# A change to a kernel

A Trainium2 kernel in raw Bass. Each change is traced through the code before it is run; then its result is given, and at the end why.

## The inputs

From the reference program:

~~~python
kernel_name = 'mk_gnn_preln_d2_gnn_r8_333e82'
~~~

The reference program's inputs, by name, type and shape:

~~~text
x: float32 [12500, 64]
src: int32 [412500]
dst: int32 [412500]
edge_attr_64: float32 [412500, 64]
L0_gnn_W1: float32 [64, 64]
L0_gnn_b1: float32 [64]
L0_gnn_W2: float32 [64, 64]
L0_gnn_b2: float32 [64]
L0_gnn_G1: float32 [64, 64]
L0_gnn_g1: float32 [64]
L0_gnn_G2: float32 [64, 64]
L0_gnn_g2: float32 [64]
L1_gnn_Ws: float32 [64, 4, 16]
L1_gnn_bs: float32 [4, 16]
L1_gnn_Wr: float32 [64, 4, 16]
L1_gnn_br: float32 [4, 16]
L1_gnn_aw: float32 [16]
L1_gnn_ab: float32 [1]
~~~

## The kernel

This version passes the check below. Parts that the changes do not touch are left out, as marked.

~~~python
import concourse.bass as bass
from concourse import mybir
from contextlib import ExitStack
f32 = mybir.dt.float32
bf16 = mybir.dt.bfloat16
i32 = mybir.dt.int32
ALU = mybir.AluOpType
ACT = mybir.ActivationFunctionType
AX = mybir.AxisListType.X
P = 128
N = 12500
F = 64
E = 412500
H = 4
HD = F // H
T = 4
CH = -(-E // (T * P))
RUN = CH * T
LAST = (E - (P - 1) * RUN) // T
E2 = E // 2
# ... lines 21 to 23 left out
NBLK = -(-E2 // BLK)
PAD_P = 86
PAD = (P * RUN - E) // PAD_P * F
NP, NJ = P, 98
NN = NP * NJ
# ... lines 29 to 32 left out
Q = 3
# ... lines 34 to 36 left out
TA, B = 24, 3
CA = -(-RUN // TA)
# ... lines 39 to 54 stand in the diff
    eng.wait_ge(sem, value)
class Order:
    def __init__(self, eng, sem, base=0):
        self.eng, self.sem, self.base, self.n = eng, sem, base, 0
# ... lines 59 to 62 left out
def edge_mlp(nc, R, A, D):
    with ExitStack() as ctx:
        def sb(name, shape, dt=f32):
            return ctx.enter_context(nc.sbuf_tensor(name, shape, dt))
        def ps(name, shape):
            return ctx.enter_context(nc.psum_tensor(name, shape, f32))
        def sem(name):
            return ctx.enter_context(nc.semaphore(name))
        dsti = sb("dsti", [P, RUN], i32)
        near = sb("near", [P, 2], i32)
        mid = sb("mid", [P, 2], i32)
        mlow = sb("mlow", [P, 1], i32)
        keep16 = R["keep16"]
        nidi = sb("nidi", [P, NC], i32)
        nid = sb("nid", [P, NC])
        pidi = sb("pidi", [P, 1], i32)
        pid = sb("pid", [P, 1])
        sample = sb("sample", [S1, S2], i32)
        samples = sb("samples_tile", [P, S1], i32)
# ... lines 82 to 93 left out
        block1 = sb("block1", [P, Q], i32)
        block2 = sb("block2", [P, Q], i32)
        less = sb("less", [P, Q])
        nodes2 = sb("nodes2", [P, Q, S2], i32)
        nodes3 = sb("nodes3", [P, Q, S3], i32)
        upto = sb("upto", [P, NC])
        before = sb("before", [P, NJ])
# ... lines 101 to 103 left out
        b2 = sb("b2", [P, 1])
# ... lines 105 to 109 left out
        padded = sem("padded")
# ... lines 111 to 134 left out
        stored = [sem(f"stored{b}") for b in range(2)]
        turn = sem("turn")
        pe_turn = sem("pe_turn")
        sp_turn = sem("sp_turn")
# ... lines 139 to 151 left out
        NI = (NBLK - 2) // 4
# ... lines 153 to 161 left out
        def column(ap):
# ... lines 163 to 165 left out
        def _(sp):
            one = dict(allow_slow_non_contiguous=True)
            def load(c, b):
                sp.dma_start(edges[b][:, :].unsqueeze(1), edges_d[:, bass.ds(c, 1), :]).then_inc(loaded[b], 16)
            def load_keep(c, b):
                for s in range(2):
                    sp.dma_start(keepb[b][s * F:(s + 1) * F, :], keep_d[s][bass.ds(c, 1), :].to_broadcast([F, BLK])).then_inc(keep_in[b], 16)
            def store(c, b):
                for k in range(2):
                    sp.wait_ge(rows_ready[k], c + 1)
                for s in range(2):
                    sp.dma_start(sums_d[s][:, bass.ds(c, 1), :], rows[b][:, s, :, :].rearrange("p j f -> p (j f)").unsqueeze(1))\
                        .then_inc(stored[b], 16)
            def store_tail():
# ... lines 180 to 183 left out
                for s in range(2):
                    at = s * E2 + whole_rows
                    sp.dma_start(D["sums"][at:at + full * J, :].rearrange("(p j) f -> p (j f)", j=J),
                                 rows[b][0:full, s, :, :].rearrange("p j f -> p (j f)")).then_inc(stored[b], 16)
                    sp.dma_start(D["sums"][at + full * J:at + TAIL, :].rearrange("(p j) f -> p (j f)", j=rest),
                                 rows[b][full:full + 1, s, 0:rest, :].rearrange("p j f -> p (j f)")).then_inc(stored[b], 16)
            def step(c, m, first=False, last=False):
# ... lines 191 to 195 left out
                if not last or c + 3 < NBLK:
                    wait(sp, scanned, c)
                    sp.sem_inc(sp_turn, 1)
# ... lines 199 to 202 left out
            sp.wait_ge(padded, 2)
# ... lines 204 to 207 left out
            sp.dma_start(near[1:P, 0:1], dst_body[:, RUN - 1:RUN], **one).then_inc(dst_in, 16)
# ... lines 209 to 214 left out
            sp.dma_start(D["keep"][0:P * RUN].rearrange("(p k) -> p k", p=P), keep16[:, :]).then_inc(keep_out, 16)
            sp.dma_start(row(D["keep"][P * RUN:]), keep16[P - 1:P, RUN - BEYOND:RUN]).then_inc(keep_out, 16)
# ... lines 217 to 220 left out
            sp.dma_start(D["samples"], sample[:, :]).then_inc(sample_out, 16)
            sp.dma_start(D["firsts"].rearrange("(p a) -> p a", a=1), sample[:, 0:1], **one).then_inc(sample_out, 16)
            sp.wait_ge(sample_out, 32)
            sp.dma_start(samples[:, :], row(D["firsts"]).to_broadcast([P, S1])).then_inc(samples_in, 16)
            sp.wait_ge(zeros_ready, 1)
            sp.dma_start(D["sums"][E:P * RUN, :].rearrange("(p k) f -> p (k f)", p=PAD_P), zeros[0:PAD_P, :]).then_inc(pads_out, 16)
# ... lines 227 to 236 left out
            sp.wait_ge(stored[0], 16 * NBLK)
            sp.wait_ge(stored[1], 16 * NBLK + 32)
        @block.tensor
        def _(pe):
            def layer1(c, m, u, round):
# ... lines 242 to 244 left out
                wait(pe, hidden_ready, n - 1)
                pe.sem_inc(pe_turn, 1)
                for k in range(2):
                    units = slice(F * k, F * k + F)
                    for s in range(2):
                        feats = slice(F * s, F * s + F)
                        last = nc.tensor.matmul(h_ps[u][units, s, :], R["w1g1"][feats, units], edges[m][feats, half], start=True, stop=True)
                last.then_inc(h_ready, 1)
            def layer2(c, u):
                n = c * 2 + u
                pe.wait_ge(hidden_ready, n + 1)
                wait(pe, gated, n * 2)
                pe.sem_inc(pe_turn, 1)
# ... lines 258 to 264 left out
            def turn_rows(c, m, k):
                pe.wait_ge(scanned, c + 1)
                wait(pe, rows_ready[k], c)
                cols = sums[m][:, :].rearrange("p (e j) -> p j e", j=J)
                for j in range(4):
                    last = nc.tensor.transpose(tr_ps[:, k, j * P:(j + 1) * P], cols[:, 4 * k + j, :], R["ident"][:, :])
                last.then_inc(turned[k], 1)
# ... lines 272 to 293 left out
        def _(act):
            def hid(c, u):
                n = c * 2 + u
                act.wait_ge(h_ready, n + 1)
                wait(act, g_ready, n - 1)
                nc.scalar.activation(hidden[u][:, :, :], h_ps[u][:, :, :], ACT.Silu, bias=R["b1g1"][:, :]).then_inc(hidden_ready, 1)
            def outs(c, m, u):
                n, half = c * 2 + u, slice(u * HB, u * HB + HB)
                act.wait_ge(v_ready, n + 1)
                if u == 0:
                    wait(act, msg_ready, c - 3)
                nc.scalar.activation(value[m][:, half], v_ps[:, :], ACT.Silu, bias=b2[:, :]).then_inc(gated, 1)
                act.wait_ge(g_ready, n + 1)
                nc.scalar.activation(gate[m][:, half], g_ps[:, :], ACT.Tanh, scale=0.5, bias=g2[:, :]).then_inc(gated, 1)
            def to_rows(c, b, pair):
                act.wait_ge(turned[1], c + 1)
                wait(act, stored[b], pair * 32)
                nc.scalar.activation(rows[b][:, :, J // 2:J, :].rearrange("p s j f -> p j s f"),
                                     tr_ps[:, 1, :].rearrange("p (j s f) -> p j s f", s=2, f=F), ACT.Copy).then_inc(rows_ready[1], 1)
# ... lines 313 to 321 left out
            for k in range(2):
                rows_k = slice(F * k, F * k + F)
                act.dma_start(R["w1g1"][rows_k, 0:F], A["L0_gnn_W1"]).then_inc(weights_in, 16)
                act.dma_start(R["w1g1"][rows_k, F:2 * F], A["L0_gnn_G1"]).then_inc(weights_in, 16)
            act.dma_start(R["b1g1"][0:F, :], column(A["L0_gnn_b1"]), **slow).then_inc(weights_in, 16)
            act.dma_start(R["b1g1"][F:2 * F, :], column(A["L0_gnn_g1"]), **slow).then_inc(weights_in, 16)
            act.dma_start(R["w2g2"][0:F, :], A["L0_gnn_W2"]).then_inc(weights_in, 16)
            act.dma_start(R["w2g2"][F:2 * F, :], A["L0_gnn_G2"]).then_inc(weights_in, 16)
            for k in range(2):
                rows_k = slice(F * k, F * k + F)
                act.dma_start(b2[rows_k, :], column(A["L0_gnn_b2"]), **slow).then_inc(weights_in, 16)
                act.dma_start(g2[rows_k, :], column(A["L0_gnn_g2"]), **slow).then_inc(weights_in, 16)
            act.dma_start(R["wsr"][:, 0:F], A["L1_gnn_Ws"].rearrange("f h d -> f (h d)")).then_inc(later_in, 16)
            act.dma_start(R["wsr"][:, F:2 * F], A["L1_gnn_Wr"].rearrange("f h d -> f (h d)")).then_inc(later_in, 16)
            act.dma_start(R["bsr"][:, 0:F], row(A["L1_gnn_bs"].rearrange("h d -> (h d)")).to_broadcast([P, F])).then_inc(later_in, 16)
            act.dma_start(R["bsr"][:, F:2 * F], row(A["L1_gnn_br"].rearrange("h d -> (h d)")).to_broadcast([P, F])).then_inc(later_in, 16)
            for h in range(H):
                act.dma_start(R["aw"][:, h * HD:(h + 1) * HD], row(A["L1_gnn_aw"]).to_broadcast([P, HD])).then_inc(later_in, 16)
            act.dma_start(R["ab"][:, :], row(A["L1_gnn_ab"]).to_broadcast([P, 1])).then_inc(later_in, 16)
# ... lines 341 to 354 left out
        def _(dve):
            def product(c, m):
                dve.wait_ge(gated, 4 * (c + 1))
                wait(dve, scanned, c - 1)
                nc.vector.scalar_tensor_tensor(msg[m % 2][:, :], gate[m][:, :], 1.0, value[m][:, :], ALU.add, ALU.mult).then_inc(msg_ready, 1)
            def scan(c, m, round, first=False):
                dve.wait_ge(msg_ready, c + 1)
                wait(dve, scanned, c)
                dve.wait_ge(keep_in[m], round * 32 + 32)
                for k in range(2):
                    wait(dve, turned[k], c - 3)
                carry = 0.0 if first else sums[(m + 3) % 4][:, BLK - 1:BLK]
                nc.vector.tensor_tensor_scan(sums[m][:, :], keepb[m][:, :], msg[m % 2][:, :], carry, ALU.mult, ALU.add).then_inc(scanned, 1)
            def to_rows(c, b, pair, first=False):
                dve.wait_ge(turned[0], c + 1)
                if not first:
                    dve.wait_ge(stored[b], pair * 32)
                nc.vector.tensor_copy(rows[b][:, :, 0:J // 2, :].rearrange("p s j f -> p j s f"),
                                      tr_ps[:, 0, :].rearrange("p (j s f) -> p j s f", s=2, f=F)).then_inc(rows_ready[0], 1)
            def count(rows, counts, q, size, n):
                cols = bass.ds(q * Q, Q)
                node = nid[:, cols].unsqueeze(2).to_broadcast([P, Q, size])
                wait(dve, counted, n - 1)
                nc.vector.tensor_tensor(below[:, :, 0:size], rows, node, ALU.is_le).then_inc(below_ready, 1)
                dve.wait_ge(below_ready, n)
                nc.vector.tensor_reduce(counts[:, cols], below[:, :, 0:size], AX, ALU.add).then_inc(counted, 1)
                dve.wait_ge(counted, n)
            def find_first(q, n):
                dve.wait_ge(samples_in, 16)
                count(samples[:, :].unsqueeze(1).to_broadcast([P, Q, S1]), count1, q, S1, n)
                nc.vector.tensor_scalar(block1[:, :], count1[:, bass.ds(q * Q, Q)], -1.0, 0.0, ALU.add, ALU.max).then_inc(block1_known, 1)
            def find_second(q, n):
                dve.wait_ge(nodes2_in, q * (16 * Q) + 16 * Q)
                count(nodes2[:, :, :], count2, q, S2, n)
                wait(dve, block2_known, q)
                nc.vector.tensor_scalar(less[:, :], count2[:, bass.ds(q * Q, Q)], -1.0, 0.0, ALU.add, ALU.max).then_inc(less_ready, 1)
# ... lines 391 to 402 left out
            def body(i, n, first=False, second=False, third=False):
                early = isinstance(i, int) and i == 0
                for j in range(4):
                    step(i * 4 + (2 + j), (2 + j) % 4, i + j // 2, i * 2 + j // 2, second=early and j < 2)
                    search(i, j, first, second, third, n)
# ... lines 408 to 412 left out
            nc.vector.memset(near[:, :], -1).then_inc(padded, 1)
            nc.vector.memset(dsti[96:P, LAST * T:RUN], -1).then_inc(padded, 1)
# ... lines 415 to 422 left out
            nc.vector.tensor_tensor(keep16[:, 1:RUN], dsti[:, 1:RUN], dsti[:, 0:RUN - 1], ALU.is_equal).then_inc(keep16_ready, 1)
# ... lines 424 to 433 left out
            do(nc.vector.tensor_tensor(R["onward"][:, :], dsti[:, RUN - 1:RUN], near[:, 1:2], ALU.is_equal))
            do(nc.vector.tensor_tensor(R["whole"][:, :], dsti[:, 0:1], dsti[:, RUN - 1:RUN], ALU.is_equal))
            do(nc.vector.tensor_tensor(R["whole"][:, :], R["whole"][:, :], R["onward"][:, :], ALU.mult))
# ... lines 437 to 458 left out
            do(nc.vector.tensor_scalar(R["last"][:, :], late[:, :], float(E), None, ALU.add))
# ... lines 460 to 477 left out
            nc.vector.tensor_copy(R["half_state"][:, :], sums[(NBLK - 1) % 4][0:F, TAIL - 1:TAIL].to_broadcast([F, P])).then_inc(state_ready, 1)
# ... lines 479 to 484 left out
        def _(pool):
            def fetch(q, rows, table, ids, known, sem):
                pool.wait_ge(known, q + 1)
                pool.sem_inc(turn, 1)
                for k in range(Q):
                    pool.indirect_dma_start(out=rows[:, k, :], out_offset=None, in_=table,
                                            in_offset=bass.IndirectOffsetOnAxis(ap=ids[:, k:k + 1], axis=0)).then_inc(sem, 16)
# ... lines 492 to 503 left out
            fetch(NQ - 1, nodes3, blocks3, block2, block2_known, nodes3_in)
            pool.dma_start(R["base"][:, :, :].rearrange("p j f -> p (j f)"), A["x"]).then_inc(x_in, 16)
            pool.wait_ge(upto_ready, 1)
            pool.dma_start(before[1:P, :], upto[0:P - 1, 0:NJ]).then_inc(before_in, 16)
            pool.dma_start(before[0:1, 1:NJ], upto[P - 1:P, 0:NJ - 1]).then_inc(before_in, 16)
            pool.wait_ge(x_in, 16)
def update_nodes(nc, R, A, D, gathered0):
    with ExitStack() as ctx:
        def sb(name, shape, dt=f32):
            return ctx.enter_context(nc.sbuf_tensor(name, shape, dt))
        def ps(name, shape):
            return ctx.enter_context(nc.psum_tensor(name, shape, f32))
        def sem(name):
            return ctx.enter_context(nc.semaphore(name))
# ... lines 518 to 538 left out
        padded = sem("padded")
        src_in = sem("src_in")
        picks_in = sem("picks_in")
# ... lines 542 to 555 left out
        sums_d = D["sums"]
        s_tab = D["s_proj"].rearrange("(j p) f -> p j f", p=P)
        @block.sync
        def _(sp):
            sp.wait_ge(padded, 1)
            src = A["src"][0:(P - 1) * RUN].rearrange("(p k) -> p k", k=RUN)
            sp.dma_start(R["src"][0:112, :], src[0:112, :]).then_inc(src_in, 16)
# ... lines 563 to 582 stand in the diff
        def _(pool):
            for j in range(NJ):
                pool.indirect_dma_start(out=agg[:, j, :], out_offset=None, in_=sums_d[0:P * RUN, :],
                                        in_offset=bass.IndirectOffsetOnAxis(ap=R["last"][:, j:j + 1], axis=0)).then_inc(agg_in[j // JB], 16)
            for k in range(NS):
                pool.wait_ge(sr_ready, k + 1)
                for m in range(JB):
                    j = k * JB + m
                    pool.indirect_dma_start(out=sums_d, out_offset=bass.IndirectOffsetOnAxis(ap=R["start"][:, j:j + 1], axis=0),
# ... lines 592 to 594 left out
            for k in range(EARLY):
                pool.indirect_dma_start(out=R["se0"][:, k, :], out_offset=None, in_=D["s_proj"],
                                        in_offset=bass.IndirectOffsetOnAxis(ap=R["src"][:, k:k + 1], axis=0)).then_inc(gathered0, 16)
# ... lines 598 to 600 left out
        def _(pe):
            nc.tensor.matmul(half_ps[:, 0:F], R["half_state"][:, :], R["ident"][0:F, 0:F], start=True, stop=True).then_inc(half_in_ps, 1)
            for k in range(NS):
                pe.wait_ge(h_ready, k + 1)
                wait(pe, hT_ready, k * len(JQ))
                for j in range(JB):
                    last = nc.tensor.transpose(hT_ps[:, j // 4, (j % 4) * P:(j % 4 + 1) * P], hh[k % 2][:, j, :], R["ident"][:, :])
                last.then_inc(hT_in_ps, 1)
                pe.wait_ge(hT_ready, (k + 1) * len(JQ))
                wait(pe, sr_ready, k)
                for j in range(JB):
                    last = nc.tensor.matmul(pr_ps[:, j // 4, (j % 4) * P:(j % 4 + 1) * P], hT[:, j, :], R["wsr"][:, :], start=True, stop=True)
                last.then_inc(pr_in_ps, 1)
        @block.scalar
        def _(act):
# ... lines 616 to 629 left out
            for k in range(NS):
                act.wait_ge(hT_in_ps, k + 1)
                wait(act, pr_in_ps, k)
                for q, w in enumerate(JQ):
                    nc.scalar.activation(hT[:, 4 * q:4 * q + w, :], hT_ps[:, q, 0:w * P].rearrange("f (j n) -> f j n", n=P), ACT.Copy)\
# ... lines 635 to 638 left out
        def _(dve):
# ... lines 640 to 651 left out
            def scale(k):
# ... lines 653 to 655 left out
                wait(dve, hT_in_ps, k - 1)
                nc.vector.tensor_scalar(hh[k % 2][:, :, :], xc, 0.0, None, ALU.max).then_inc(h_ready, 1)
                dve.wait_ge(h_ready, k + 1)
            def project(k):
# ... lines 660 to 664 left out
                    do(nc.vector.tensor_tensor(sr[k % 2][:, 4 * q:4 * q + w, :], pr_ps[:, q, 0:w * P].rearrange("n (j c) -> n j c", c=P),
                                               R["bsr"][:, :].unsqueeze(1).to_broadcast([P, w, 2 * F]), ALU.add))
# ... lines 667 to 673 stand in the diff
            do(nc.vector.tensor_reduce(mean[:, :], x[:, :, :], AX, ALU.add))
            do(nc.vector.tensor_scalar(mean[:, :], mean[:, :], 1.0 / F, None, ALU.mult))
# ... lines 676 to 679 left out
            dve.sem_inc(var_x, 1)
# ... lines 681 to 686 left out
            column = dve.value_load(R["mcol"][0:1, 0:1], min_val=0, max_val=NJ - 1)
            dve.wait_ge(half_in_ps, 1)
            crossing = R["base"][:, bass.ds(column, 1), :]
# ... lines 690 to 697 left out
def attention(nc, R, A, D, gathered0):
    with ExitStack() as ctx:
        def sb(name, shape, dt=f32):
            return ctx.enter_context(nc.sbuf_tensor(name, shape, dt))
        def ps(name, shape):
            return ctx.enter_context(nc.psum_tensor(name, shape, f32))
        def sem(name):
            return ctx.enter_context(nc.semaphore(name))
        idx = [sb(f"idx{b}", [P, TA], i32) for b in range(B)]
        se = [R["se0"]] + [sb(f"se{b}", [P, TA, F]) for b in range(1, B)]
        rs = [sb(f"rs{b}", [P, TA, F]) for b in range(B)]
        rnew = sb("rnew", [P, F, TA])
        rlast = sb("rlast", [P, F])
        z = [sb(f"z{b}", [P, F, TA]) for b in range(B)]
        t1 = sb("t1", [P, F, TA])
        wse = sb("wse", [P, H, HE, TA])
        lg = sb("lg", [P, H, TA])
        lgb = sb("lgb", [P, H, TA])
        knegf = [sb(f"knegf{b}", [P, H, TA]) for b in range(B)]
        mx = [sb(f"mx{b}", [P, H, TA]) for b in range(B)]
        step = sb("step", [P, H * TA])
        exin = sb("exin", [P, H * TA])
        decin = sb("decin", [P, H * TA + H])
        dec = sb("dec", [P, H * TA + H])
        tmp = sb("tmp", [P, H, HE])
        nlast = sb("nlast", [P, H, HE])
        keep = sb("keepf", [P, RUN])
        keep0 = sb("keep0", [P, CA])
# ... lines 726 to 732 stand in the diff
        def rneg(w):
            return held_ps[:, 0:F * w].rearrange("p (f t) -> p f t", t=w)
# ... lines 735 to 737 left out
            return work_ps[:, 0:H * HE * w].rearrange("p (h e t) -> p h e t", h=H, e=HE)
        def ex_ps(w):
# ... lines 740 to 746 stand in the diff
        prepared = sem("prepared")
        idx_ready = sem("idx_ready")
        turn = sem("turn")
        sp_turn = sem("sp_turn")
        gathered = [gathered0] + [sem(f"agathered{b}") for b in range(1, B)]
        rs_in = [sem(f"rs_in{b}") for b in range(B)]
# ... lines 753 to 768 left out
        rows_ready = sem("rows_ready")
        state_out = sem("state_out")
# ... lines 771 to 779 stand in the diff
        def _(sp):
            def load(c, b):
                w = width(c)
                sp.dma_start(rs[b][:, 0:w, :].rearrange("p k f -> p (k f)"), rs_d[:, bass.ds(c * (TA * F), w * F)]).then_inc(rs_in[b], 16)
            def store(c, b):
                sp.wait_ge(rows_ready, (c + 1) * 2)
# ... lines 786 to 850 stand in the diff
                w = width(c)
                keep_c = keep[:, bass.ds(c * TA, w)]
                nc.scalar.activation(rneg(w), keep_c.unsqueeze(1).to_broadcast([P, F, w]), ACT.Copy).then_inc(keepf_ready, 1)
                nc.scalar.activation(narrow(knegf[b], w), keep_c.unsqueeze(1).to_broadcast([P, H, w]), ACT.Copy, bias=-BIG, scale=BIG)\
                    .then_inc(kneg_ready, 1)
            def index(c, b):
                w = width(c)
                nc.scalar.activation(idx[b][:, 0:w], R["src"][:, bass.ds(c * TA, w)], ACT.Copy).then_inc(idx_ready, 1)
            def tanh(c, b):
                w = width(c)
                act.wait_ge(z_ready, c + 1)
                wait(act, r_ready, c)
                nc.scalar.activation(narrow(t1, w), narrow(z[b], w), ACT.Tanh, scale=0.5).then_inc(mish_steps, 1)
            def mish_head(c, b):
                t = narrow(t1, width(c))
# ... lines 866 to 868 left out
                nc.scalar.activation(t, t, ACT.Ln, bias=1.0, scale=0.25).then_inc(mish_steps, 1)
            def mish_tail(c):
# ... lines 871 to 884 stand in the diff
                        act.wait_ge(z_ready, c + 2)
                    nc.scalar.activation(ex_bank[:, 0:H * w], exin[:, 0:H * w], ACT.Exp).then_inc(ex_ready, 1)
                    nc.scalar.activation(dec[:, 0:H * w + H], decin[:, 0:H * w + H], ACT.Exp).then_inc(dec_ready, 1)
                    act.wait_ge(dec_ready, c + 1)
# ... lines 889 to 929 stand in the diff
                dve.wait_ge(rnew_ready, c + 1)
                wait(dve, rlast_ready, c)
                nc.vector.scalar_tensor_tensor(new[:, :, 0], rs[b][:, 0, :], km1[:, bass.ds(c, 1)], rlast[:, :], ALU.mult, ALU.add)\
                    .then_inc(carried, 1)
                dve.wait_ge(carried, c + 1)
                nc.vector.tensor_tensor_scan(held_ps[:, 0:F * w], held_ps[:, 0:F * w], flat(new), 0.0, ALU.mult, ALU.add)\
                    .then_inc(held, 1)
# ... lines 937 to 953 stand in the diff
                    do = Order(dve, chain, c * STEP + PREP)
                    dve.wait_ge(r_ready, c + 1)
                    do(nc.vector.scalar_tensor_tensor(mish, mish, 0.5, narrow(z[b], w), ALU.subtract, ALU.mult))
                    do(nc.vector.tensor_tensor(mish, mish, R["aw"][:, :].unsqueeze(2).to_broadcast([P, F, w]), ALU.mult))
                    do(nc.vector.tensor_reduce(lgs, mish.rearrange("p (h d) t -> p h t d", h=H), AX, ALU.add))
                    do(nc.vector.tensor_scalar(lgs_b, lgs, R["ab"][:, :], None, ALU.add))
# ... lines 960 to 966 stand in the diff
                    do(nc.vector.tensor_tensor(fade, steps, flat(top), ALU.subtract))
                    do(nc.vector.scalar_tensor_tensor(decin[:, H * w:H * w + H], mx[before][:, :, TA - 1], kn0[:, bass.ds(c, 1)], top[:, :, 0],
                                                      ALU.add, ALU.subtract))
# ... lines 970 to 976 stand in the diff
                                            exs.unsqueeze(2).to_broadcast([P, H, HD, w]), ALU.mult).then_inc(se_used, 1)
                    dve.wait_ge(dec_ready, c + 1)
                    do(nc.vector.tensor_tensor(tmp[:, :, :], nlast[:, :, :], dec[:, H * w:H * w + H].unsqueeze(2).to_broadcast([P, H, HE]), ALU.mult))
                    dve.wait_ge(se_used, c + 1)
                    do(nc.vector.tensor_tensor(sums[:, :, :, 0], sums[:, :, :, 0], tmp[:, :, :], ALU.add))
                    dve.wait_ge(decf_ready, c + 1)
                    do(nc.vector.tensor_tensor_scan(work_ps[:, 0:H * HE * w], work_ps[:, 0:H * HE * w],
                                                    sums.rearrange("p h e t -> p (h e t)"), 0.0, ALU.mult, ALU.add))
                    do(nc.vector.tensor_copy(nlast[:, :, :], num(w)[:, :, :, w - 1]))
# ... lines 986 to 992 stand in the diff
            do(nc.vector.tensor_copy(keep0[:, :], keep[:, 0:RUN:TA]))
            do(nc.vector.tensor_scalar(km1[:, :], keep0[:, :], -1.0, None, ALU.add))
            do(nc.vector.tensor_scalar(kn0[:, :], km1[:, :], BIG, None, ALU.mult))
            do(nc.vector.memset(keep[:, 0:RUN:TA], 0.0))
# ... lines 997 to 999 left out
            do(nc.vector.memset(mx[B - 1][:, :, :], -BIG))
# ... lines 1001 to 1014 stand in the diff
def finish(nc, R, A, D, out, ABW=F + H):
    with ExitStack() as ctx:
        def sb(name, shape, dt=f32):
            return ctx.enter_context(nc.sbuf_tensor(name, shape, dt))
        def ps(name, shape):
            return ctx.enter_context(nc.psum_tensor(name, shape, f32))
        def sem(name):
            return ctx.enter_context(nc.semaphore(name))
# ... lines 1023 to 1047 left out
        gathered = [sem(f"fgathered{b}") for b in range(2)]
# ... lines 1049 to 1053 left out
        def _(sp):
            with sp.Fori(0, NS // 2) as i:
                for b in range(2):
                    sp.wait_ge(res_ready, i * 2 + b + 1)
                    sp.dma_start(out_v[:, bass.ds((i * 2 + b) * JB, JB), :], res[b][:, :, :]).then_inc(out_done[b], 16)
# ... lines 1059 to 1061 left out
        def _(pool):
            at = lambda ap: bass.IndirectOffsetOnAxis(ap=ap, axis=0)
            pool.indirect_dma_start(out=got[:, :], out_offset=None, in_=D["states"], in_offset=at(R["mend"][:, :])).then_inc(got_in, 16)
            pool.wait_ge(mended, 1)
            pool.indirect_dma_start(out=D["states"], out_offset=at(R["mend"][:, :]), in_=got[:, :], in_offset=None).then_inc(mended_out, 16)
            pool.wait_ge(mended_out, 16)
            for k in range(NS):
                wait(pool, taken, k - 1)
                for m in range(JB):
                    pool.indirect_dma_start(out=q[k % 2][:, m, :], out_offset=None, in_=D["states"],
                                            in_offset=at(R["end"][:, k * JB + m:k * JB + m + 1])).then_inc(gathered[k % 2], 16)
        @block.tensor
        def _(pe):
# ... lines 1075 to 1087 left out
        def _(act):
# ... lines 1089 to 1092 left out
        def _(dve):
# ... lines 1094 to 1100 left out
            nc.vector.tensor_scalar(drop[:, :], R["whole"][:, :].to_broadcast([P, H]), -1.0, BIG, ALU.add, ALU.mult).then_inc(pe_do[0], 1)
# ... lines 1102 to 1111 left out
            do(nc.vector.tensor_scalar(e[:, 0, :], e[:, 0, :], R["whole"][:, :], None, ALU.mult))
            do(nc.vector.tensor_scalar(e[:, 1, :], e[:, 1, :], R["onward"][:, :], None, ALU.mult))
# ... lines 1114 to 1129 left out
            for k in range(NS):
                b, cols = k % 2, slice(k * JB, (k + 1) * JB)
                dve.wait_ge(gathered[b], (k // 2 + 1) * 16 * JB)
# ... lines 1133 to 1135 left out
                wait(dve, out_done[b], k // 2 * 16)
# ... lines 1137 to 1141 left out
def gnn_program(nc, A, out):
    D = {
        "keep": nc.dram_tensor("keep", [E2 + NBLK * BLK], bf16).ap(),
        "samples": nc.dram_tensor("samples", [S1, S2], i32).ap(),
        "firsts": nc.dram_tensor("firsts", [S1], i32).ap(),
        "sums": nc.dram_tensor("sums", [P * RUN + NN, F], f32).ap(),
        "states": nc.dram_tensor("states", [P * RUN, ROW], f32).ap(),
        "s_proj": nc.dram_tensor("s_proj", [NN, F], f32).ap(),
    }
    with ExitStack() as ctx:
        shapes = {
            "base": ([NP, NJ, F], f32), "src": ([P, RUN], i32), "keep16": ([P, RUN], bf16), "ident": ([P, P], f32),
            "w1g1": ([P, 2 * F], f32), "w2g2": ([P, F], f32), "b1g1": ([P, 1], f32),
# ... lines 1155 to 1161 stand in the diff
        edge_mlp(nc, R, A, D)
        gathered0 = ctx.enter_context(nc.semaphore("agathered0"))
        update_nodes(nc, R, A, D, gathered0)
        attention(nc, R, A, D, gathered0)
        finish(nc, R, A, D, out)
_INS = ["x", "src", "dst", "edge_attr_64", "L0_gnn_W1", "L0_gnn_b1", "L0_gnn_W2", "L0_gnn_b2", "L0_gnn_G1", "L0_gnn_g1",
        "L0_gnn_G2", "L0_gnn_g2", "L1_gnn_Ws", "L1_gnn_bs", "L1_gnn_Wr", "L1_gnn_br", "L1_gnn_aw", "L1_gnn_ab"]
def kernel(**inputs):
# ... lines 1170 to 1174 left out
    for name in _INS:
# ... lines 1176 to 1181 left out
        args[name] = nc.dram_tensor(f"in_{name}", a.shape, mybir.dt.from_np(a.dtype), kind="ExternalInput").ap()
# ... lines 1183 to 1186 left out
~~~

## The check

Each version is built for the chip and then run in the instruction-level simulator with its race detector on. The run must end, and the outputs must be finite and agree with the reference within bounds. A version can fail by a data race, a semaphore race, a deadlock, NaN or inf, wrong values, a read of memory that it has not written, or a refusal by the build. The simulator fills memory that was never written with NaN and refuses most reads of bytes that still belong to an earlier tile.

## Change 1, to the kernel above

~~~diff
--- before.py
+++ after.py
@@ -39,16 +39,46 @@
 TL = RUN - (CA - 1) * TA
 EARLY = 8
 BEYOND = E2 + NBLK * BLK - P * RUN
-PICK, GANG, COLS = 1, 16, 1
-SPLIT = sum(((i * B + PICK + 1) * TA - COLS + n) + (P - 1) * RUN >= E for i in range(CA // B) for n in range(COLS)) // COLS
-SHARE = P
-PIECES = [(n, g) for n in range(COLS) for g in range(P // GANG) if n == 0 or g * GANG < SHARE]
+GANG = 16
+PATTERN = [(0, 1), (1, 0), (1, 2), (2, 1)]
+NPICK = len(PATTERN)
+ROUND = 3
+SB = (CA // B - 3) // ROUND
+PICKS = SB * NPICK + 2
 BIG = 1e30
 EPS = 1e-5
 def width(c):
     return TL if isinstance(c, int) and c == CA - 1 else TA
 def narrow(tile, w):
     return tile[:, :, :].rearrange("p a t -> p (a t)")[:, 0:tile.shape[1] * w].rearrange("p (a t) -> p a t", t=w)
+class Body:
+    def __init__(self, s, u):
+        if u >= ROUND:
+            s, u = s + 1, u - ROUND
+        self.s, self.u, self.i = s, u, s * ROUND + (u + 1)
+    def after(self, b):
+        return (Body(self.s, self.u + 1), b - B) if b >= B else (self, b)
+    def chunk(self, b):
+        return self.i * B + b
+    def picks(self, b):
+        if isinstance(self.s, int) and (self.s < 0 or self.chunk(b) == CA - 1):
+            return False
+        return (self.u, b) in PATTERN
+    def pick(self, b):
+        return self.s * NPICK + PATTERN.index((self.u, b))
+    def landed(self, b):
+        if isinstance(self.s, int) and self.s < 0:
+            return 16 * TA
+        every = sum(at[1] == b for at in PATTERN)
+        here = sum(at[1] == b and at[0] <= self.u for at in PATTERN)
+        if isinstance(self.s, int) and self.chunk(b) == CA - 1:
+            here += TA - TL - ((self.u, b) in PATTERN)
+        return self.s * (16 * (TA * ROUND - every)) + 16 * (TA * (self.u + 2) - here)
+FIRST, LAST_TWO = Body(-1, ROUND - 1), [Body(SB, 0), Body(SB, 1)]
+def column_of(m):
+    s, j = divmod(m, NPICK)
+    u, b = PATTERN[j]
+    return (Body(s, u).chunk(b) + 1) * TA - 1
 def wait(eng, sem, value):
     if isinstance(value, int) and value <= 0:
         return
@@ -563,20 +593,19 @@
             sp.dma_start(R["src"][112:P - 1, :], src[112:P - 1, :]).then_inc(src_in, 16)
             sp.dma_start(R["src"][P - 1:P, 0:LAST * T], A["src"][(P - 1) * RUN:E].rearrange("(a k) -> a k", a=1)).then_inc(src_in, 16)
             sp.wait_ge(padded, 2)
-            for i in range(CA // B):
-                for n in range(COLS):
-                    column = A["src"][(i * B + PICK + 1) * TA - COLS + n::RUN]
-                    even = column.shape[0] // GANG
-                    sp.dma_start(R["picks"][0:even, i, n, :], column[0:even * GANG].rearrange("(g q) -> g q", q=GANG), allow_slow_non_contiguous=True)\
-                        .then_inc(picks_in, 16)
-                    if column.shape[0] < P:
-                        sp.dma_start(R["picks"][even:even + 1, i, n, 0:GANG - 1], column[even * GANG:P - 1].rearrange("(g q) -> g q", g=1),
-                                     allow_slow_non_contiguous=True).then_inc(picks_in, 16)
+            for m in range(PICKS):
+                column = A["src"][column_of(m)::RUN]
+                even = column.shape[0] // GANG
+                sp.dma_start(R["picks"][0:even, m, :], column[0:even * GANG].rearrange("(g q) -> g q", q=GANG), allow_slow_non_contiguous=True)\
+                    .then_inc(picks_in, 16)
+                if column.shape[0] < P:
+                    sp.dma_start(R["picks"][even:even + 1, m, 0:GANG - 1], column[even * GANG:P - 1].rearrange("(g q) -> g q", g=1),
+                                 allow_slow_non_contiguous=True).then_inc(picks_in, 16)
             for k in range(NS):
                 sp.wait_ge(sr_ready, k + 1)
                 sp.dma_start(s_tab[:, k * JB:(k + 1) * JB, :], sr[k % 2][:, :, 0:F]).then_inc(tabled[k % 2], 16)
             sp.wait_ge(src_in, 48)
-            sp.wait_ge(picks_in, 16 * COLS * (CA // B + SPLIT))
+            sp.wait_ge(picks_in, 16 * (PICKS + sum(column_of(m) + (P - 1) * RUN >= E for m in range(PICKS))))
             for b in range(2):
                 sp.wait_ge(tabled[b], 16 * (NS // 2))
         @block.gpsimd
@@ -667,7 +696,7 @@
                 dve.sem_inc(sr_ready, 1)
             nc.vector.memset(epst[:, :], EPS).then_inc(eps_ready, 1)
             nc.vector.memset(R["src"][96:P, LAST * T:RUN], 0).then_inc(padded, 1)
-            nc.vector.memset(R["picks"][:, :, :, :], 0).then_inc(padded, 1)
+            nc.vector.memset(R["picks"][:, :, :], 0).then_inc(padded, 1)
             pairs = [slice(2 * JB * k, 2 * JB * (k + 1)) for k in range(NS // 2)]
             spread = lambda x: x.unsqueeze(2).to_broadcast([P, 2 * JB, F])
             x = R["base"]
@@ -726,7 +755,7 @@
         km1 = sb("km1", [P, CA])
         kn0 = sb("kn0", [P, CA])
         heads = sb("heads", [P, F])
-        fetched = sb("fetched", [P, COLS, F])
+        fetched = [sb(f"fetched{j}", [P, F]) for j in range(NPICK)]
         rows = [sb(f"arows{b}", [P, TA, ROW]) for b in range(B)]
         held_ps, work_ps = ps("held_ps", [P, 4 * 512]), ps("work_ps", [P, 4 * 512])
         ex_bank = held_ps[:, 3 * 512:3 * 512 + H * TA]
@@ -740,7 +769,7 @@
             return ex_bank[:, 0:H * w].rearrange("p (h t) -> p h t", h=H)
         def weighted(w):
             return wse[:, :, :, :].rearrange("p h e t -> p (h e t)")[:, 0:H * HE * w].rearrange("p (h e t) -> p h e t", h=H, e=HE)
-        fetched_in = sem("fetched_in")
+        fetched_in = [sem(f"fetched_in{j}") for j in range(NPICK)]
         placed = sem("placed")
         heads_in = sem("heads_in")
         heads_out = sem("heads_out")
@@ -771,9 +800,6 @@
         stored = [sem(f"astored{b}") for b in range(B)]
         block = ctx.enter_context(nc.Block())
         NI = CA // B
-        def landed(i, b):
-            columns = TA - COLS if b == PICK else TA
-            return i * (16 * columns) + 16 * TA - 16 * (TA - width(i * B + b))
         rs_d = D["sums"][0:P * RUN, :].rearrange("(p k) f -> p (k f)", p=P)
         st_d = D["states"][0:P * RUN, :].rearrange("(p k) f -> p (k f)", p=P)
         @block.sync
@@ -786,65 +812,73 @@
                 w = width(c)
                 sp.dma_start(st_d[:, bass.ds(c * (TA * ROW), w * ROW)], rows[b][:, 0:w, :].rearrange("p k f -> p (k f)")).then_inc(stored[b], 16)
             nodes = [sp.alloc_register(f"node{g}") for g in range(GANG)]
-            def fetch(i, pieces):
-                for n, g in pieces:
-                    first = g * GANG
-                    size = GANG if n == 0 else min(GANG, SHARE - first)
-                    sp.reg_load(nodes[0:size], R["picks"][g:g + 1, bass.ds(i, 1), n, 0:size].rearrange("a i q -> a (i q)"))
-                    for q in range(size):
+            def fetch(s, pieces):
+                for piece in pieces:
+                    ahead, j, g = piece // (NPICK * P // GANG), piece // (P // GANG) % NPICK, piece % (P // GANG)
+                    m = (s + ahead) * NPICK + j
+                    if g == 0 and not (isinstance(m, int) and m < NPICK):
+                        sp.wait_ge(placed, m + 1)
+                        sp.sem_inc(sp_turn, 1)
+                    sp.reg_load(nodes, R["picks"][g:g + 1, bass.ds(m, 1), :].rearrange("a i q -> a (i q)"))
+                    for q in range(GANG):
                         node = sp.snap(nodes[q], min_val=0, max_val=NN - 1)
-                        sp.dma_start(fetched[first + q:first + q + 1, n, :], D["s_proj"][bass.ds(node, 1), :]).then_inc(fetched_in, 16)
-            def body(i, first=False, last=False):
+                        sp.dma_start(fetched[j][g * GANG + q:g * GANG + q + 1, :], D["s_proj"][bass.ds(node, 1), :]).then_inc(fetched_in[j], 16)
+            def body(at, last=False):
+                first, whole = at is FIRST, at.s == SB if isinstance(at.s, int) else False
                 for b in range(B):
-                    c = i * B + b
+                    c = at.chunk(b)
                     if not last:
                         sp.wait_ge(carried, c + 1)
                         load(c + B, b)
                     if not (first and b < 2):
                         store(c - 2, (b + 1) % B)
-                    if not last:
-                        if b == 0 and not first:
-                            sp.wait_ge(placed, i)
-                            sp.sem_inc(sp_turn, 1)
-                        fetch(i + 1, PIECES[len(PIECES) * b // B:len(PIECES) * (b + 1) // B])
+                    lot = P // GANG
+                    if first:
+                        fetch(0, range(2 * lot * b // B, 2 * lot * (b + 1) // B))
+                    elif not whole:
+                        n = at.u * B + b
+                        fetch(at.s, [2 * lot + k for k in range(NPICK * lot * n // (ROUND * B), NPICK * lot * (n + 1) // (ROUND * B))])
             sp.wait_ge(heads_in, 16)
             sp.dma_start(D["sums"][0:P * RUN, :].rearrange("(p k) f -> p k f", p=P)[:, 0:1, :], heads[:, :].unsqueeze(1)).then_inc(heads_out, 16)
             load(1, 1)
             load(2, 2)
             sp.wait_ge(heads_out, 16)
             load(0, 0)
-            body(0, first=True)
-            with sp.Fori(1, NI - 2) as i:
-                body(i)
-            body(NI - 2)
-            body(NI - 1, last=True)
+            body(FIRST)
+            with sp.Fori(0, SB) as s:
+                for u in range(ROUND):
+                    body(Body(s, u))
+            body(LAST_TWO[0])
+            body(LAST_TWO[1], last=True)
             store(CA - 2, (CA - 2) % B)
             store(CA - 1, (CA - 1) % B)
             for b in range(B):
                 sp.wait_ge(stored[b], 16 * NI)
         @block.gpsimd
         def _(pool):
-            def gather(i, b, first=False):
-                c = i * B + b
+            def gather(at, b):
+                c, first = at.chunk(b), at is FIRST
                 if not first:
                     pool.wait_ge(se_used, c - B + 1)
                     pool.wait_ge(idx_ready, c - B + 1)
                     pool.sem_inc(turn, 1)
                 node = R["src"][:, b * TA:(b + 1) * TA] if first else idx[b][:, :]
-                for k in range(EARLY if first and b == 0 else 0, TA - COLS if not first and b == PICK else width(c)):
+                for k in range(EARLY if first and b == 0 else 0, TA - 1 if at.picks(b) else width(c)):
                     pool.indirect_dma_start(out=se[b][:, k, :], out_offset=None, in_=D["s_proj"],
                                             in_offset=bass.IndirectOffsetOnAxis(ap=node[:, k:k + 1], axis=0)).then_inc(gathered[b], 16)
             pool.indirect_dma_start(out=heads[:, :], out_offset=None, in_=D["sums"][0:P * RUN, :],
                                     in_offset=bass.IndirectOffsetOnAxis(ap=R["head"][:, :], axis=0)).then_inc(heads_in, 16)
             for b in range(B):
-                gather(0, b, first=True)
-            with pool.Fori(1, NI - 1) as i:
+                gather(FIRST, b)
+            with pool.Fori(0, SB) as s:
+                for u in range(ROUND):
+                    for b in range(B):
+                        gather(Body(s, u), b)
+            for at in LAST_TWO:
                 for b in range(B):
-                    gather(i, b)
+                    gather(at, b)
             for b in range(B):
-                gather(NI - 1, b)
-            for b in range(B):
-                pool.wait_ge(gathered[b], landed(NI - 1, b))
+                pool.wait_ge(gathered[b], LAST_TWO[1].landed(b))
         @block.scalar
         def _(act):
             def spread_keep(c, b):
@@ -871,14 +905,14 @@
                 act.wait_ge(mish_steps, c * 3 + 3)
                 wait(act, rows_ready, c * 2)
                 nc.scalar.activation(act_ps(width(c)), narrow(t1, width(c)), ACT.Exp, scale=-1.0).then_inc(r_ready, 1)
-            def body(i, first=False, last=False):
+            def body(at, last=False):
                 for b in range(B):
-                    c = i * B + b
+                    c, first = at.chunk(b), at is FIRST
                     b1, b2 = (b + 1) % B, (b + 2) % B
                     w = width(c)
                     mish_tail(c)
                     if not last:
-                        act.wait_ge(gathered[b], landed(i, b))
+                        act.wait_ge(gathered[b], at.landed(b))
                         index(c + B, b)
                     act.wait_ge(exin_ready, c + 1)
                     if not (last and b + 1 >= B):
@@ -889,41 +923,45 @@
                     nc.scalar.activation(num(w), dec[:, 0:H * w].rearrange("p (h t) -> p h t", h=H).unsqueeze(2).to_broadcast([P, H, HE, w]),
                                          ACT.Copy).then_inc(decf_ready, 1)
                     if not first:
-                        act.wait_ge(stored[b], i * 16)
+                        act.wait_ge(stored[b], at.i * 16)
                     nc.scalar.activation(rows[b][:, 0:w, H * HE:ROW], narrow(mx[b], w).rearrange("p h t -> p t h"), ACT.Copy).then_inc(rows_ready, 1)
                     if not (last and b + 1 >= B):
                         tanh(c + 1, b1)
                     if not (last and b + 2 >= B):
                         act.wait_ge(se_used, c + 1)
                         spread_keep(c + 2, b2)
-                    if b2 == PICK and not last:
-                        act.wait_ge(fetched_in, i * (16 * P * COLS) + 16 * P * COLS)
-                        nc.scalar.activation(se[b2][:, TA - COLS:TA, :], fetched[:, :, :], ACT.Copy).then_inc(placed, 1)
+                    ahead, _ = at.after(b + 2)
+                    if not (last and b + 2 >= B) and ahead.picks(b2):
+                        j = PATTERN.index((ahead.u, b2))
+                        act.wait_ge(fetched_in[j], ahead.s * (16 * P) + 16 * P)
+                        nc.scalar.activation(se[b2][:, TA - 1, :], fetched[j][:, :], ACT.Copy).then_inc(placed, 1)
                     if not (last and b + 1 >= B):
                         mish_head(c + 1, b1)
                     act.wait_ge(summed, c + 1)
                     nc.scalar.activation(rows[b][:, 0:w, 0:H * HE], num(w).rearrange("p h e t -> p t (h e)"), ACT.Copy).then_inc(rows_ready, 1)
+            act.sem_inc(placed, NPICK)
             act.wait_ge(prepared, 1)
             spread_keep(0, 0)
             act.wait_ge(z_ready, 1)
             spread_keep(1, 1)
             tanh(0, 0)
             mish_head(0, 0)
-            body(0, first=True)
-            with act.Fori(1, NI - 2) as i:
-                body(i)
-            body(NI - 2)
-            body(NI - 1, last=True)
+            body(FIRST)
+            with act.Fori(0, SB) as s:
+                for u in range(ROUND):
+                    body(Body(s, u))
+            body(LAST_TWO[0])
+            body(LAST_TWO[1], last=True)
         @block.vector
         def _(dve):
             flat = lambda x: x.rearrange("p f t -> p (f t)")
             STEP = 15
-            def receivers(i, b, more=True):
-                i, b = i + b // B, b % B
-                c = i * B + b
+            def receivers(at, b, more=True):
+                at, b = at.after(b)
+                c = at.chunk(b)
                 w = width(c)
                 hold, new = rneg(w), narrow(rnew, w)
-                dve.wait_ge(rs_in[b], i * 16 + 16)
+                dve.wait_ge(rs_in[b], at.i * 16 + 16)
                 dve.wait_ge(keepf_ready, c + 1)
                 nc.vector.scalar_tensor_tensor(new, hold, 1.0, rs[b][:, 0:w, :].rearrange("p k f -> p f k"),
                                                ALU.subtract, ALU.mult).then_inc(rnew_ready, 1)
@@ -937,17 +975,17 @@
                 dve.wait_ge(held, c + 1)
                 if more:
                     nc.vector.tensor_scalar(rlast[:, :], hold[:, :, w - 1], keep0[:, bass.ds(c + 1, 1)], None, ALU.mult).then_inc(rlast_ready, 1)
-            def add_senders(i, b):
-                i, b = i + b // B, b % B
-                c = i * B + b
+            def add_senders(at, b):
+                at, b = at.after(b)
+                c = at.chunk(b)
                 w = width(c)
-                dve.wait_ge(gathered[b], landed(i, b))
-                if b == PICK:
-                    wait(dve, placed, i)
+                dve.wait_ge(gathered[b], at.landed(b))
+                if at.picks(b):
+                    dve.wait_ge(placed, at.pick(b) + (NPICK + 1))
                 nc.vector.tensor_tensor(narrow(z[b], w), se[b][:, 0:w, :].rearrange("p k f -> p f k"), rneg(w), ALU.subtract).then_inc(z_ready, 1)
-            def body(i, last=False):
+            def body(at, last=False):
                 for b in range(B):
-                    c, before = i * B + b, (b + 2) % B
+                    c, before = at.chunk(b), (b + 2) % B
                     w = width(c)
                     mish, lgs, lgs_b, kneg, top, sums = act_ps(w), narrow(lg, w), narrow(lgb, w), narrow(knegf[b], w), narrow(mx[b], w), weighted(w)
                     steps, fade, exs = step[:, 0:H * w], decin[:, 0:H * w], ex_ps(w)
@@ -960,7 +998,7 @@
                     do(nc.vector.scalar_tensor_tensor(lgs_b[:, :, 0], mx[before][:, :, TA - 1], kn0[:, bass.ds(c, 1)], lgs_b[:, :, 0],
                                                       ALU.add, ALU.max))
                     dve.wait_ge(kneg_ready, c + 1)
-                    if not (isinstance(i, int) and i == 0):
+                    if at is not FIRST:
                         dve.wait_ge(rows_ready, (c - B) * 2 + 2)
                     do(nc.vector.tensor_tensor_scan(flat(top), flat(kneg), flat(lgs_b), 0.0, ALU.add, ALU.max))
                     do(nc.vector.tensor_tensor(steps[:, 1:], flat(top)[:, 0:H * w - 1], flat(kneg)[:, 1:], ALU.add))
@@ -970,7 +1008,7 @@
                     do(nc.vector.scalar_tensor_tensor(exin[:, 0:H * w], flat(lgs), R["ab"][:, :], flat(top), ALU.add, ALU.subtract))
                     dve.sem_inc(exin_ready, 1)
                     if not (last and b + 1 >= B):
-                        add_senders(i, b + 1)
+                        add_senders(at, b + 1)
                     dve.wait_ge(ex_ready, c + 1)
                     do(nc.vector.tensor_copy(sums[:, :, HD, :], exs))
                     nc.vector.tensor_tensor(sums[:, :, 0:HD, :], se[b][:, 0:w, :].rearrange("p k (h d) -> p h d k", h=H),
@@ -986,7 +1024,7 @@
                     dve.sem_inc(summed, 1)
                     assert do.n == STEP, do.n
                     if not (last and b + 2 >= B):
-                        receivers(i, b + 2, more=not (last and b + 2 == B - 1))
+                        receivers(at, b + 2, more=not (last and b + 2 == B - 1))
             do = Order(dve, chain)
             do(nc.vector.memset(keep[:, 0:1], 0.0))
             do(nc.vector.tensor_copy(keep[:, 1:RUN], R["keep16"][:, 1:RUN]))
@@ -1001,14 +1039,15 @@
             do(nc.vector.memset(step[:, 0:1], -BIG))
             dve.sem_inc(prepared, 1)
             PREP = do.n
-            receivers(0, 0)
-            add_senders(0, 0)
-            receivers(0, 1)
-            body(0)
-            with dve.Fori(1, NI - 2) as i:
-                body(i)
-            body(NI - 2)
-            body(NI - 1, last=True)
+            receivers(FIRST, 0)
+            add_senders(FIRST, 0)
+            receivers(FIRST, 1)
+            body(FIRST)
+            with dve.Fori(0, SB) as s:
+                for u in range(ROUND):
+                    body(Body(s, u))
+            body(LAST_TWO[0])
+            body(LAST_TWO[1], last=True)
             nc.vector.tensor_copy(R["state"][:, 0:H * HE], nlast[:, :, :].rearrange("p h e -> p (h e)")).then_inc(state_out, 1)
             nc.vector.tensor_copy(R["state"][:, H * HE:ROW], narrow(mx[(CA - 1) % B], TL)[:, :, TL - 1]).then_inc(state_out, 1)
             dve.wait_ge(state_out, 2)
@@ -1155,7 +1194,7 @@
             "wsr": ([F, 2 * F], f32), "bsr": ([P, 2 * F], f32), "aw": ([P, F], f32), "ab": ([P, 1], f32),
             "pres": ([NP, NJ], f32), "end": ([NP, NJ], i32), "last": ([NP, NJ], i32), "start": ([NP, NJ], i32),
             "head": ([P, 1], i32), "mend": ([P, 1], i32), "mcol": ([P, 1], i32), "mhot": ([P, 1], f32), "cont": ([P, 1], f32),
-            "half_state": ([F, P], f32), "picks": ([P // GANG, CA // B, COLS, GANG], i32), "se0": ([P, TA, F], f32), "onward": ([P, 1], f32),
+            "half_state": ([F, P], f32), "picks": ([P // GANG, PICKS, GANG], i32), "se0": ([P, TA, F], f32), "onward": ([P, 1], f32),
             "whole": ([P, 1], f32), "state": ([P, ROW], f32),
         }
         R = {k: ctx.enter_context(nc.sbuf_tensor(f"r_{k}", s, d)) for k, (s, d) in shapes.items()}
~~~

### Trace

1. Hunks in diff order.
   - Constants: `PICK/COLS/SPLIT/SHARE/PIECES` become `PATTERN`, `NPICK=4`, `ROUND=3`, `SB`, `PICKS`, class `Body`, `FIRST`, `LAST_TWO`, `column_of`.
   - update_nodes sync: `R["picks"]` is loaded per pick m, with a new `picks_in` total.
   - update_nodes vector: 3-D memset of `picks`.
   - attention: four `fetched` tiles and four `fetched_in` semaphores; `landed` moves into `Body`.
   - sync: `fetch` spreads pieces over nine chunks and waits on `placed`.
   - gpsimd: `gather` skips column 23 where `at.picks(b)`.
   - scalar: `act.sem_inc(placed, NPICK)`, and placement into `se[b2]` for all b2.
   - vector: `receivers`, `add_senders`, `body` take a `Body`.
   - Shape of `picks`: [8, 58, 16].

2. Numbers. CH=806, RUN=3224, CA=135, TL=8, NI=45, SB=(45-3)//3=14, PICKS=58. `FIRST` has i=-3+3=0. The loop gives i=3s+u+1, so 1..42 for s=0..13. `LAST_TWO` gives 43 and 44. All 45 bodies appear once on each engine. `after` on u=2 gives `Body(s+1,0)`, i=3s+4, the successor of 3s+3. `FIRST.after(3)` is `Body(0,0)`, i=1. The trip count is whole.

3. Which chunks are picks? Per round: (0,1), (1,0), (1,2), (2,1). `Body(14,0)` b=1 is chunk 130, pick 56. `Body(14,1)` b=0 is chunk 132, pick 57. Its b=2 is chunk 134, which `self.chunk(b) == CA - 1` excludes. 56+2=58 agrees with `PICKS`. `FIRST` is excluded by s<0. For a loop s the int tests are skipped, but no loop body or its successor reaches chunk 134, so the pattern alone is right.

4. Picks load. `column_of(0)`: Body(0,0), chunk 4, column 119, the last column of chunk 4. The slice has 128 elements while column+409448<412500, that is column<3052, otherwise 127. With 127, even=7, and the second DMA fills row 7, entries 0..14, from `column[112:127]`. Entry 15 keeps the memset 0, a legal node. The wait adds one 16 for exactly the same condition. The memset is ordered by `padded` 2. Every byte that `reg_load` reads is written in the preceding block. Closed.

5. Space. `picks` goes from 2880 to 3712 B and `fetched` from 256 to 1024 B, 1600 B together. The printed attention tiles add up to about 110 KB and the R tiles to about 60 KB, well under 208 KiB. The growth seen by edge_mlp is 832 B; its total cannot be formed because its tile lines are left out.

6. `gathered` counts. `FIRST`: 24 gathers, for b=0 with 8 of them early on `gathered0`: 384. For b=1, s=0, u=0: `16*(48-1)`=752, real 24+23=47 gathers, 752. u=1: 16*(72-1)=1136, real 71. u=2: 16*(96-2)=1504, real 94. s=1, u=0: 16*(72-2)+752=1872, real 94+23=117, 1872. Last, b=2, (14,1): base here=1 plus 24-8-1=15 gives 16, so 14*16*71+16*56. Real: 24+14*71+24+8, the same. Exact waits, and the next gather on a buffer needs `se_used`, so no later increment can stand in for an earlier one.

7. Does the `placed` offset agree everywhere? It starts at 4 from `act.sem_inc(placed, NPICK)`. After picks 0..m it reads m+5. The vector wait is `at.pick(b) + (NPICK + 1)`=m+5. The sync reuse wait for pick m is `m + 1`=4+(m-4)+1, so pick m-4 has been copied out. For s=0, m=2 and m=3 wait for 3 and 4, met by the initial 4. Only ScalarE increments it, and the initial add precedes every placement behind several waits. No ambiguity.

8. Fetch pieces. `FIRST`: pieces 0..15, split 0-4, 5-9, 10-15: picks 0 and 1. In a round, 16+k for k=0..31 over n=0..8 (boundaries 0,3,7,10,14,17,21,24,28,32): m=4s+2, 4s+3, then 4s+4, 4s+5. s=13 ends at m=57, in bounds for 58. No piece is missed, and g=0 always comes first for its m, so its wait covers g=1..7 on the same queue.

9. Could ScalarE wait for a fetch that SyncE cannot reach? The placement is in the body of chunk c for chunk c+2.
   - Pick 0 (chunk 4) is placed in body 2; its pieces 0..7 are issued in sync chunks 0 and 1.
   - Pick 1 (chunk 6) is placed in body 4; its pieces end in sync chunk 2, after `rows_ready` 2 from chunk 0.
   - Pick 4s+2 is placed at n=3; pieces end at n=2.
   - Pick 4s+3 is placed at n=5; pieces end at n=4.
   - Pick 4s+4 is placed at n=8; pieces end at n=6.
   - Pick 4s+5 is placed in the next round's n=1; pieces end at n=8.

   Sync at chunk c needs `carried` c+1, which `receivers` issues two bodies ahead, and `rows_ready` for chunk c-2. Both precede ScalarE's wait in a later body.

10. The reverse direction: sync waiting on `placed`. Pick 4s+2 at n=0 needs 4s-2, placed at n=3 of the round before. Pick 4s+3 at n=2 needs 4s-1, placed at n=5 before. Pick 4s+4 at n=4 needs pick 4s, placed at the previous round's n=8. Pick 4s+5 at n=7 needs 4s+1, placed at n=1 (s=0: pick 1, in body 4). All earlier, so no cycle.

11. `fetched_in[j]`: 128 DMAs of 16 is 2048 per pick. The wait is `ahead.s * (16 * P) + 16 * P`, the full total. The Trainium skill's DMA page warns that two DMAs in flight on one semaphore can fill a partial count; here the whole batch is awaited, and the next batch on that j waits for `placed`. The overwrite of `fetched[j]` is ordered behind the completed copy.

12. The new hazard: column 23 of `se[b]` is now written by gathers for some chunks and by ScalarE for others. The ScalarE write for chunk c+2 follows `act.wait_ge(se_used, c + 1)`; chunk c-1, the buffer's former user, is counted in that. Its gather had landed, since `add_senders` waits for `gathered[b]` before the reads that lead to `se_used`. In the other direction, the gather for chunk c waits `se_used` c-2, whose VectorE reads followed `placed`. While chunk c+2 is itself gathered, only columns 0..22 are written. Ordered both ways. For b=0 the buffer is `R["se0"]`, with no other user in this block.

13. Tail placements. Pick 56 is placed at Body(13,2), b=2, inside the loop with s+1=14, waiting for 15*2048 on j=0. That semaphore serves m=0,4,..,56: 15 batches. Pick 57 is placed in LAST_TWO[0], b=1, on j=1: also 15. In LAST_TWO[1], b=0 looks at chunk 134, False, and its gather issues all 8 columns. Agreement across the three engines.

14. Remaining items. `first, whole = at is FIRST, ...` parses as a pair; LAST_TWO has s==SB, so it fetches nothing. `stored[b]` waits `at.i*16`, `rs_in` waits `at.i*16+16`, as many loads and stores as chunks of b. `width` sees an int only outside the loop, and loop chunks never reach 134. `se[b2][:, TA-1, :]` and `fetched[j][:, :]` are both [128, 64] fp32 SBUF, legal for ScalarE. Snaps per loop trip rise from 128 to 512; the old form already snapped far more than its sixteen registers, so no limit is shown here.

15. Weighing. No count, order or bound fails in the printed lines. The riskiest new access is ScalarE's write to column 23 of a buffer whose former chunk was fully gathered by DMA; `act.wait_ge(se_used, c + 1)` closes it. The remaining doubt lies with the builder over the longer loop bodies. The forecast is a pass.

Verdict before the run: it passes the check (chance of passing: 86 in 100).

### Result

The version passed the check. It also gave the right result on a Trainium2 chip.

## Why change 1 passed

A near version failed with a semaphore race:

~~~text
SemaphoreRace: Activation (I-10701) waits for semaphore $186 fetched_in >= 2048, which can be met by SP (I-3474) (incremented it to 16), SP (I-3481) (incremented it to 32), SP (I-3488) (incremented it to 48), SP (I-3495) (incremented it to 64), SP (I-3502) (incremented it to 80), SP (I-3509) (incremented it to 96), SP (I-3516) (incremented it to 112), SP (I-3523) (incremented it to 128), SP (I-3530) (incremented it to 144), SP (I-3537) (incremented it to 160), SP (I-3544) (incremented it to 176), SP (I-3551) (incremented it to 192), SP (I-3558) (incremented it to 208), SP (I-3565) (incremented it to 224), SP (I-3572) (incremented it to 240), SP (I-3579) (incremented it to 256), SP (I-3587) ( [cut]
~~~

From that version to this one:

~~~diff
--- before.py
+++ after.py
@@ -770,5 +770,5 @@
         def weighted(w):
             return wse[:, :, :, :].rearrange("p h e t -> p (h e t)")[:, 0:H * HE * w].rearrange("p (h e t) -> p h e t", h=H, e=HE)
-        fetched_in = sem("fetched_in")
+        fetched_in = [sem(f"fetched_in{j}") for j in range(NPICK)]
         placed = sem("placed")
         heads_in = sem("heads_in")
@@ -818,10 +818,10 @@
                     m = (s + ahead) * NPICK + j
                     if g == 0 and not (isinstance(m, int) and m < NPICK):
-                        sp.wait_ge(placed, m - NPICK + 1)
+                        sp.wait_ge(placed, m + 1)
                         sp.sem_inc(sp_turn, 1)
                     sp.reg_load(nodes, R["picks"][g:g + 1, bass.ds(m, 1), :].rearrange("a i q -> a (i q)"))
                     for q in range(GANG):
                         node = sp.snap(nodes[q], min_val=0, max_val=NN - 1)
-                        sp.dma_start(fetched[j][g * GANG + q:g * GANG + q + 1, :], D["s_proj"][bass.ds(node, 1), :]).then_inc(fetched_in, 16)
+                        sp.dma_start(fetched[j][g * GANG + q:g * GANG + q + 1, :], D["s_proj"][bass.ds(node, 1), :]).then_inc(fetched_in[j], 16)
             def body(at, last=False):
                 first, whole = at is FIRST, at.s == SB if isinstance(at.s, int) else False
@@ -933,11 +933,12 @@
                     ahead, _ = at.after(b + 2)
                     if not (last and b + 2 >= B) and ahead.picks(b2):
-                        m = ahead.pick(b2)
-                        act.wait_ge(fetched_in, m * (16 * P) + 16 * P)
-                        nc.scalar.activation(se[b2][:, TA - 1, :], fetched[PATTERN.index((ahead.u, b2))][:, :], ACT.Copy).then_inc(placed, 1)
+                        j = PATTERN.index((ahead.u, b2))
+                        act.wait_ge(fetched_in[j], ahead.s * (16 * P) + 16 * P)
+                        nc.scalar.activation(se[b2][:, TA - 1, :], fetched[j][:, :], ACT.Copy).then_inc(placed, 1)
                     if not (last and b + 1 >= B):
                         mish_head(c + 1, b1)
                     act.wait_ge(summed, c + 1)
                     nc.scalar.activation(rows[b][:, 0:w, 0:H * HE], num(w).rearrange("p h e t -> p t (h e)"), ACT.Copy).then_inc(rows_ready, 1)
+            act.sem_inc(placed, NPICK)
             act.wait_ge(prepared, 1)
             spread_keep(0, 0)
@@ -981,5 +982,5 @@
                 dve.wait_ge(gathered[b], at.landed(b))
                 if at.picks(b):
-                    dve.wait_ge(placed, at.pick(b) + 1)
+                    dve.wait_ge(placed, at.pick(b) + (NPICK + 1))
                 nc.vector.tensor_tensor(narrow(z[b], w), se[b][:, 0:w, :].rearrange("p k f -> p f k"), rneg(w), ALU.subtract).then_inc(z_ready, 1)
             def body(at, last=False):
~~~

The easiest place to break was the count of fetched rows. A pick is 128 separate DMAs from SyncE, and the batches of picks 0 and 1 are both issued in the `FIRST` body with no wait between them. In the near version all picks shared one `fetched_in`. The wait for pick 0, `fetched_in >= 2048`, could therefore be met partly by pick 1's DMAs while a row of pick 0 was still missing. The message names that wait and SyncE increments from 16 upward. Its list is cut, so picks 0 and 1 as the mixed batches are likely.

This version gives each slot `fetched_in[j]` and waits for `ahead.s * (16 * P) + 16 * P`, the full total of all batches issued so far on that j. The next batch on j starts only after `sp.wait_ge(placed, m + 1)`. With the initial `act.sem_inc(placed, NPICK)`, that means pick m-4 has been copied out.

The deciding rule is in the message: a wait must not be reachable by other increments that are ordered neither after the wait nor after the increments it counts. The Trainium skill's DMA page gives the chip side: DMAs in flight that share a semaphore can fill each other's counts. The offset of `placed` also changed; in the near version the symbolic `m - NPICK + 1` starts at -1 for s=0, j=2. No message concerns that.

The trace in hindsight. The forecast was right. Step 11 decided it: 128 × 16 = 2048 per batch, the full total awaited per j, and the next batch held behind `placed`; step 7 supplies the matching offset. Recounted: 58 picks, 15 batches each on j=0 and j=1, `gathered` totals 752, 1136, 1504, 1872, piece boundaries 0, 3, 7, 10, 14, 17, 21, 24, 28, 32, all as stated. Step 5's "about 110 KB" rests on `HE` and `ROW`, whose definitions are left out, and its edge_mlp total was left open. The pass settles that space doubt and step 15's doubt about the builder and the longer loop bodies.

To carry over. When a change lets several batches of DMAs be in flight at once and a wait is for only some of them, check that each batch slot has its own semaphore, that the wait asks for the slot's full total, and that the next batch on it starts only after a wait showing the previous batch was consumed.
